# A change to a kernel

A Trainium2 kernel in raw Bass. Each change is traced through the code before it is run; then its result is given, and at the end why.

## The inputs

From the reference program:

~~~python
kernel_name = 'mk_vit_tower_d1_tok_img256_r4_9300f0'
~~~

The reference program's inputs, by name, type and shape:

~~~text
x: float32 [4, 1, 1024, 64]
L0_tok_d_gamma_batched: float32 [1024, 1024]
L0_tok_Wq: float32 [64, 64]
L0_tok_bq: float32 [64]
L0_tok_Wk: float32 [64, 64]
L0_tok_bk: float32 [64]
L0_tok_Wv: float32 [64, 64]
L0_tok_bv: float32 [64]
L0_tok_Wo: float32 [64, 64]
L0_tok_bo: float32 [64]
L0_tok_prelu_a: float32 []
L0_attn_Wx: float32 [64, 128]
L0_attn_bx: float32 [128]
L0_attn_Wbc: float32 [64, 256]
L0_attn_bbc: float32 [256]
L0_attn_Wd: float32 [64, 128]
L0_attn_bd: float32 [128]
L0_attn_Wy: float32 [128, 64]
L0_attn_by: float32 [64]
L0_ffn_gate_w: float32 [64, 16]
L0_ffn_gate_b: float32 [16]
L0_ffn_w1: float32 [16, 64, 128]
L0_ffn_w2: float32 [16, 64, 128]
L0_ffn_w3: float32 [16, 128, 64]
~~~

## The kernel

This version passes the check below. Parts that the changes do not touch are left out, as marked.

~~~python
from contextlib import ExitStack
import concourse.bass as bass
from concourse import mybir
F32 = mybir.dt.float32
BF16 = mybir.dt.bfloat16
I32 = mybir.dt.int32
ALU = mybir.AluOpType
ACT = mybir.ActivationFunctionType
AX_X = mybir.AxisListType.X
PE_ENGINE = mybir.EngineType.PE
SP_ENGINE = mybir.EngineType.SP
P = 128
NB, T, D = 4, 1024, 64
CH = 128
NE, HID = 16, 128
HALVES, UNITS = 2, 4
LAST = UNITS - 1
BH = NB // HALVES
CW = T // 2
JT = T // P
UT = BH * CW // P
TT = UT // BH
STEPS = JT
ALL_STEPS = UNITS * STEPS
PARTS = UNITS - 1
OWN, SHARED = NE, 2 * UT
BLOCKS = OWN + SHARED
GB = 4
PAIRS = GB // 2
GROUPS = BLOCKS // GB
OWN_GROUPS = OWN // GB
SHARED_GROUPS = SHARED // GB
ROUTED = PARTS * GROUPS
DENSE = 2 * NE
ALL_GROUPS = ROUTED + DENSE
EPS = 1e-5
LAST_TILES = 4
COMBINES = UT // LAST_TILES
D0, X0, B0, C0, SSMCOLS = 0, 128, 256, 384, 512
BK, BQ, BX, BB, BC, BD, PRELU, BO, BY, NVEC = 0, 1, 2, 3, 4, 5, 6, 7, 8, 9
NEG_A, NEG_BO, HALF_BD, NDER = 0, 1, 2, 3
VW, VB, VO, VCOLS = 0, 128, 256, 320
BEAT = {
    "relu": (0, 0), "sq1": (2, 3), "std1": (2, 4), "tanh_table": (9, 6), "turned": (8, 5), "tanh": (11, 7),
    "keep": (11, 7), "half": (26, 21), "sqrt_table": (11, 15), "sq2": (17, 14), "std2": (18, 14),
    "h": (22, 16), "center1": (3, 3), "turn": (6, 6), "d": (7, 7), "x": (9, 8), "b": (10, 9), "c": (13, 11),
    "out": (15, 13), "center2": (17, 14), "turn_h": (21, 15), "count": (24, 17), "owner_row": (31, 21),
    "prelu": (2, 0), "var1": (4, 4), "scale1": (5, 5), "xs": (9, 8), "bx": (10, 9), "scan0": (13, 10),
    "scan1": (13, 10), "read": (13, 11), "residual": (14, 12), "var2": (18, 14), "scale2": (19, 15),
    "logits": (19, 15), "mark0": (21, 15), "one0": (22, 15), "mark1": (22, 16), "one1": (23, 16),
    "place": (24, 17), "slots": (25, 17), "spread": (26, 17), "owners": (32, 22), "weights": (30, 22),
    "x_turn": (0, 17), "dispatch": (0, 23),
}
ROUTING = ("count", "owner_row", "place", "slots", "spread", "owners")
MIX_LAG = 1
PV_LAG = 3
UB = 2 * STEPS
BEATS = UNITS * UB - 2 + PV_LAG + max(last for _, last in BEAT.values()) + 1
PROJ1_BEATS = {5: "V", 7: "K0", 8: "Q0", 9: "K1", 10: "Q1"}
GATE_W_BEAT = 12
SLOT_BUFS = 4
ACT_BUFS = 3
RES_LAG = 3
STORE_LAG = 7
LATE_PARTS = (2,)
FFN_BEAT = 65
FFN_RATES = (2, 2, 2, 2, 2, 2, 2, 1, 2, 3, 1, 2, 2, 1, 3, 3, 4, 4, 3, 3, 3, 1, 3, 1)
POOL_ORDER = ("s0", "s1", "s2", "g0", "g1", "g2")
PIECES = 4
WEIGHT_BUFS = 4
RES_BUFS = 4
COMBINE_AFTER = (ROUTED + 4, ROUTED + 8, ROUTED + 14, ROUTED + 19, ROUTED + 25, ALL_GROUPS)
WARM = 50
WARM2 = 20
def unit_end(u):
    return UB * (u + 1) - 2 + PV_LAG
def due(name, m):
    return [u for u in range(UNITS) if m - unit_end(u) == BEAT[name][u == LAST] and not (u == LAST and name in ROUTING)]
def expert_pieces_at(m):
    k = m - FFN_BEAT
    if not 0 <= k < len(FFN_RATES):
        return []
    first = sum(FFN_RATES[:k])
    return [divmod(i, PIECES) for i in range(first, first + FFN_RATES[k])]
EARLY_PIECES = sum(len(expert_pieces_at(m)) for m in range(BEATS))
def out_order():
    order = []
    routed = [("routed", r, m) for r in range(PARTS) for m in range(COMBINES)]
    for n in range(ALL_GROUPS + 1):
        if n > ROUTED and (n - ROUTED) % NE == 0:
            order.append(("dense", LAST, (n - ROUTED) // NE - 1))
        order += [part for part, after in zip(routed, COMBINE_AFTER) if after == n]
    return order
OUT_ORDER = out_order()
def build_layer(nc, xT, dgT, wqk, vecs, wssm, wgate, rows, wvo, wy, w12, w3, out):
    with ExitStack() as ctx:
        def sb(name, shape, dt=F32):
            return ctx.enter_context(nc.sbuf_tensor(name, shape, dt))
        def sem(name):
            return ctx.enter_context(nc.semaphore(name))
        slots_dram = [nc.dram_tensor(f"slots{r}", [BLOCKS * P, D], F32).ap() for r in range(PARTS)]
        results_dram = [nc.dram_tensor(f"results{r}", [BLOCKS * P, D], F32).ap() for r in range(PARTS)]
        xs = sb("xs", [P, HALVES, T])
        kq = sb("kq", [P, HALVES, 2, T])
        dg = sb("dg", [P, 2, JT, CW])
        v = sb("v", [P, HALVES, JT, BH, D])
        mixed = sb("mixed", [P, 2, BH, CW])
        hT = sb("hT", [P, 2, CW])
# ... lines 109 to 130 left out
        w12_sb = sb("w12_sb", [P, NE, 2 * HID])
        w12_shared = sb("w12_shared", [P, WEIGHT_BUFS, PAIRS, 2 * HID])
        w3_sb = sb("w3_sb", [P, NE * D])
# ... lines 134 to 137 left out
        ident = sb("ident", [P, P])
        center_m = sb("center_m", [P, P])
        before = sb("before", [P, P], BF16)
# ... lines 141 to 164 left out
        slots = sb("slots", [P, SLOT_BUFS, GB, D])
        slots_t = sb("slots_t", [P, 2, PAIRS, P])
        silu = sb("silu", [P, 2, 2, PAIRS * P])
        act = sb("act", [P, ACT_BUFS, 2, PAIRS * P])
        res = sb("res", [P, RES_BUFS, GB, D])
        back_v = sb("back_v", [P, PARTS, UT, 2, D])
        nT2 = sb("nT2", [P, CW])
        dispatch = sb("dispatch", [P, 2, UT, NE])
        scaled = sb("scaled", [P, GB, D])
        ring = ctx.enter_context(nc.psum_tensor("ring", [P, 4, CW], F32))
        acc = ctx.enter_context(nc.psum_tensor("acc", [P, CW], F32))
        side = ctx.enter_context(nc.psum_tensor("side", [P, 2, CW], F32))
        turn = ctx.enter_context(nc.psum_tensor("turn", [P, CW], F32))
        ld_wqk, ld_vec, ld_wvo, ld_small, ld_w3 = (sem(f"ld_{n}") for n in ("wqk", "vec", "wvo", "small", "w3"))
        ld_w12 = sem("ld_w12")
# ... lines 180 to 187 left out
        scores_done, mixed_done, pv_done = sem("scores_done"), sem("mixed_done"), sem("pv_done")
# ... lines 189 to 200 left out
        h2_done, h_done = sem("h2_done"), sem("h_done")
        chosen_done, count_done, count_read = sem("chosen_done"), sem("count_done"), sem("count_read")
        slot_done, owner_done = sem("slot_done"), sem("owner_done")
        spread_done, owner_row = sem("spread_done"), sem("owner_row")
# ... lines 205 to 207 left out
        sturned, sin_done = sem("sturned"), sem("sin_done")
        hid_done, silu_done, act_done = sem("hid_done"), sem("silu_done"), sem("act_done")
        res_done, res_read = sem("res_done"), sem("res_read")
        stored = [sem(f"stored{i}") for i in range(RES_BUFS)]
        gathered = [sem(f"gathered{i}") for i in range(PARTS * COMBINES)]
        x_turned, nT2_done = sem("x_turned"), sem("nT2_done")
        dispatch_done, sum_read, summed = sem("dispatch_done"), sem("sum_read"), sem("summed")
        combined = sem("combined")
        out_done = sem("out_done")
        dve_step = sem("dve_step")
        block = ctx.enter_context(nc.Block())
        def unit_of(u):
            return u // 2, u % 2
        def load_of_dg(th, j):
            return ld_dg[4 * th + j // 2]
        def rows_b(b):
            return slice(b * D, (b + 1) * D)
        slots_bank = acc[:, 0:PAIRS * P]
        def result_bank(n):
            bank = turn if n >= ROUTED and (n - ROUTED) % 2 else acc
            return bank[:, 0:GB * D]
        def own_expert(block):
            return NE - 1 - block
        def hidden_banks(n):
            return ring[:, 2 * (n % 2):2 * (n % 2) + 2, :]
        def tiles(bank):
            return bank.rearrange("p (i d) -> p i d", d=D)
        KQ_ORDER = ("K0", "Q0", "K1", "Q1")
        def kq_bank(hh, name):
            if hh == 0:
                return side[:, 0 if name[0] == "K" else 1, :]
            return {"K0": turn[:, :], "Q0": side[:, 0, :], "K1": side[:, 1, :], "Q1": turn[:, :]}[name]
        def v_bank(hh, c):
            return (turn[:, :], acc[:, :])[c] if hh == 0 else side[:, c, :]
        def kq_part(hh, name):
            c = int(name[1])
            return kq[:, hh, 0 if name[0] == "K" else 1, c * CW:(c + 1) * CW]
        @block.sync
        def _(sp):
            def load_x(hh, c):
                sp.dma_start(xs[:, hh, c * CW:(c + 1) * CW],
                             xT[hh * BH:(hh + 1) * BH, :, c * CW:(c + 1) * CW].rearrange("b d t -> (b d) t")
                             ).then_inc(ld_x[hh][c], 16)
            def load_dg(th, jj):
                sp.dma_start(dg[:, th, 2 * jj:2 * jj + 2, :],
                             dgT[2 * jj * P:(2 * jj + 2) * P, th * CW:(th + 1) * CW]
                             .rearrange("(a p) t -> p a t", p=P)).then_inc(ld_dg[4 * th + jj], 16)
            sp.dma_start(wqk_sb[:, :], wqk).then_inc(ld_wqk, 16)
            load_x(0, 0)
            sp.dma_start(wvo_sb, wvo).then_inc(ld_wvo, 16)
# ... lines 258 to 274 left out
            for r in (0, D):
                sp.dma_start(w12_sb[r:r + D, :, :], w12.rearrange("(e d) c -> d e c", d=D)).then_inc(ld_w12, 16)
            sp.dma_start(w3_sb[:, :], w3).then_inc(ld_w3, 16)
            def load_slots(n):
                r, g = divmod(n, GROUPS)
                if g == 0:
                    sp.wait_ge(scattered[r], 16 * 2 * UT)
                if n >= SLOT_BUFS:
                    sp.wait_ge(sturned, n - SLOT_BUFS + 1)
                sp.dma_start(slots[:, n % SLOT_BUFS, :, :],
                             slots_dram[r][g * GB * P:(g + 1) * GB * P, :]
                             .rearrange("(n p) c -> p n c", p=P)).then_inc(ld_slots[n % SLOT_BUFS], 16)
            def load_weights(r, i):
                if i == 0:
                    sp.wait_ge(owner_done, r + 1)
                k = r * SHARED_GROUPS + i
                _, owner = nc.values_load_multi_w_load_instructions(
                    owner_i[0:1, k * GB:(k + 1) * GB], engines=[SP_ENGINE], min_val=0, max_val=NE - 1,
                    skip_runtime_bounds_check_because="the owner of a block is at most NE - 1")
                if r >= 1:
                    sp.wait_ge(hid_done, (r - 1) * GROUPS + OWN_GROUPS + i + 1)
                for j in range(GB):
                    sp.dma_start(w12_shared[rows_b(j % 2), k % WEIGHT_BUFS, j // 2, :],
                                 w12[bass.ds(owner[j] * D, D), :]).then_inc(ld_shared[k % WEIGHT_BUFS], 16)
            def store_results(n):
                r, g = divmod(n, GROUPS)
                sp.wait_ge(res_read, n + 1)
                sp.dma_start(results_dram[r][g * GB * P:(g + 1) * GB * P, :]
                             .rearrange("(n p) d -> p n d", p=P), res[:, n % RES_BUFS]).then_inc(stored[n % RES_BUFS], 16)
            n_stored = 0
            for n in range(ROUTED):
                r, g = divmod(n, GROUPS)
                behind = RES_LAG + 1 if g == 0 and r in LATE_PARTS else STORE_LAG
                while n_stored <= n - behind:
                    store_results(n_stored)
                    n_stored += 1
                load_slots(n)
                if 1 <= g <= SHARED_GROUPS:
                    load_weights(r, g - 1)
            for n in range(n_stored, ROUTED):
                store_results(n)
            def out_tiles(r, i0, n_tiles, b):
                hh, c = unit_of(r)
                t0, nt = c * TT + i0 // BH, n_tiles // BH
                sp.dma_start(
                    out[hh * BH + b, t0 * P:(t0 + nt) * P, :].rearrange("(t p) d -> p t d", p=P),
                    h[:, r, i0:i0 + n_tiles, :].rearrange("p (t b) d -> p t b d", b=BH)[:, :, b, :]).then_inc(out_done, 16)
            done = 0
            for kind, r, m in OUT_ORDER:
                if kind == "routed":
                    done += 1
                    sp.wait_ge(combined, done)
                else:
                    sp.wait_ge(summed, (m + 1) * NE)
                for b in range(BH):
                    out_tiles(r, m * LAST_TILES, LAST_TILES, b)
            sp.wait_ge(out_done, 16 * BH * len(OUT_ORDER))
        @block.gpsimd
        def _(pool):
            n = [0]
            def link(ins):
                n[0] += 1
                ins.then_inc(consts_pool, 1)
                pool.wait_ge(consts_pool, n[0])
# ... lines 339 to 359 left out
            def scatter(r):
                pool.wait_ge(zeroed, 16 * PARTS)
                pool.wait_ge(norm_done[1], r + 1)
                pool.wait_ge(slot_done, r + 1)
                for i in range(UT):
                    for k in range(2):
                        pool.indirect_dma_start(
                            out=slots_dram[r], out_offset=bass.IndirectOffsetOnAxis(ap=slot_i[:, r, k, i:i + 1], axis=0),
                            in_=n2[:, r % 2, i, :], in_offset=None).then_inc(scattered[r], 16)
            def gather(r):
                for i in range(RES_BUFS):
                    pool.wait_ge(stored[i], 16 * ((r + 1) * GROUPS // RES_BUFS))
                for i in range(UT):
                    for k in range(2):
                        pool.indirect_dma_start(
                            out=back_v[:, r, i, k, :], out_offset=None, in_=results_dram[r],
                            in_offset=bass.IndirectOffsetOnAxis(ap=slot_i[:, r, k, i:i + 1], axis=0)
                        ).then_inc(gathered[r * COMBINES + i // LAST_TILES], 16)
# ... lines 378 to 380 left out
        def _(s):
            def take_kq(hh, name):
                n = 4 * hh + KQ_ORDER.index(name)
                s.wait_ge(kq_proj, n + 1)
                col = BK if name[0] == "K" else BQ
                s.activation(kq_part(hh, name), kq_bank(hh, name), ACT.Identity, bias=vec[:, col:col + 1]).then_inc(kq_done, 1)
            def relus(u):
                s.wait_ge(pv_done, (u + 1) * STEPS)
                if u >= 1:
                    s.wait_ge(c_done, u)
                if u >= 2:
                    s.wait_ge(h2_done, u - 1)
                s.activation(hT[:, u % 2, :], acc[:, :], ACT.Relu, bias=vec[:, BO:BO + 1]).then_inc(relu_done, 1)
                s.activation(relu_neg[:, :], acc[:, :], ACT.Relu, scale=-1.0, bias=der[:, NEG_BO:NEG_BO + 1]).then_inc(relu_done, 1)
            def norm_squares(which, u):
                s.wait_ge(cen_done[which], u + 1)
                if which == 0 and u >= 1:
                    s.wait_ge(var_done[1], u)
                if which == 1:
                    s.wait_ge(var_done[0], u + 1)
                bank = (turn[:, :], side[:, 1, :])[which]
                s.activation(squares[:, :, :].rearrange("p i d -> p (i d)"), bank, ACT.Square).then_inc(squared[which], 1)
            def norm_std(which, u):
                s.wait_ge(var_done[which], u + 1)
                s.activation(stats[:, which, 1, :], stats[:, which, 0, :], ACT.Sqrt, scale=1.0 / D,
                             bias=eps[:, 0:1]).then_inc(std_done[which], 1)
            def load_table(u, n, func):
                s.activation(spare[:, 4 * u + n:4 * u + n + 1], eps[:, :], func)
            def take_turned(u):
                s.wait_ge(turned, u + 1)
                s.activation(nT[:, :], turn[:, :], ACT.Copy).then_inc(nT_done, 1)
            def take_d(u):
                s.wait_ge(d_done, u + 1)
                if u >= 1:
                    s.wait_ge(wy_done, u)
                    s.wait_ge(scan_done, 2 * u)
                s.activation(tnh[:, :, :], side[:, :, :], ACT.Tanh, scale=0.5, bias=der[:, HALF_BD:HALF_BD + 1]).then_inc(tanh_done, 1)
                s.wait_ge(tanh_done, u + 1)
                s.activation(drive[:, :, :], tnh[:, :, :], ACT.Copy, scale=0.5, bias=0.5).then_inc(sig_done, 1)
            def take_keep(u):
                s.activation(keep[:, :, :], tnh[:, :, :], ACT.Copy, scale=-0.5, bias=0.5).then_inc(keep_done, 1)
            def take_h(u):
                s.wait_ge(h2_done, u + 1)
                s.activation(h[:, u].rearrange("p i d -> p (i d)"), side[:, 1, :], ACT.Copy).then_inc(h_done, 1)
            def take_x(u):
                s.wait_ge(x_turned, 1)
                s.activation(nT2[:, :], side[:, 0, :], ACT.Copy).then_inc(nT2_done, 1)
            def half_tanhs(u):
                s.wait_ge(diff_done, u + 1)
                s.activation(half_tanh[:, u], diff[:, u], ACT.Tanh, scale=0.5).then_inc(half_done, 1)
            def take_slots(n):
                s.wait_ge(sturned, n + 1)
                if n >= 2:
                    s.wait_ge(hid_done, n - 1)
                s.activation(slots_t[:, n % 2].rearrange("p n c -> p (n c)"), slots_bank, ACT.Copy).then_inc(sin_done, 1)
            def silus(n):
                s.wait_ge(hid_done, n + 1)
                if n >= 2:
                    s.wait_ge(act_done, n - 1)
                s.activation(silu[:, n % 2], hidden_banks(n)[:, :, 0:PAIRS * P], ACT.Silu).then_inc(silu_done, 1)
            def take_result(n):
                s.wait_ge(res_done, n + 1)
                if n >= RES_BUFS:
                    s.wait_ge(stored[n % RES_BUFS], 16 * (n // RES_BUFS))
                s.activation(res[:, n % RES_BUFS].rearrange("p n d -> p (n d)"), result_bank(n), ACT.Copy).then_inc(res_read, 1)
            def expert_piece(n, piece):
                if piece == 0 and n < ROUTED:
                    take_slots(n)
                if piece == 2 and RES_LAG <= n < ROUTED + RES_LAG:
                    take_result(n - RES_LAG)
                if piece == 3 and 1 <= n <= ALL_GROUPS:
                    silus(n - 1)
            s.wait_ge(consts_pool, 1)
            s.activation(spare[:, 0:1], ones_f[:, :], ACT.Tanh)
            s.wait_ge(ld_vec, 16)
            s.wait_ge(der_done, 1)
            for name in KQ_ORDER:
                take_kq(0, name)
            s.wait_ge(consts, 1)
            for m in range(BEATS):
# ... lines 461 to 480 left out
                for u in due("tanh", m):
                    take_d(u)
                for u in due("half", m):
                    half_tanhs(u)
                if LAST in due("x_turn", m):
                    take_x(LAST)
                for u in due("keep", m):
                    take_keep(u)
                for u in due("sqrt_table", m):
                    load_table(u, 3, ACT.Sqrt)
                for n, piece in expert_pieces_at(m):
                    expert_piece(n, piece)
            for piece_no in range(EARLY_PIECES, (ALL_GROUPS + RES_LAG) * PIECES):
                expert_piece(*divmod(piece_no, PIECES))
        @block.tensor
        def _(pe):
            def warm_up(n):
                for i in range(n):
                    pe.matmul(ring[:, 0, 0:P], ones[:, :], ones[:, :], start=True, stop=True)
            def project_kq(hh, name):
# ... lines 501 to 503 left out
                if hh == 0 and c == 1:
                    pe.wait_ge(kq_done, 1 if name == "K1" else 2)
                if hh == 1 and name == "K0":
                    pe.wait_ge(v_done, 1)
# ... lines 508 to 513 left out
                pe.matmul(kq_bank(hh, name), wqk_sb[:, w0:w0 + P], xs[:, hh, c * CW:(c + 1) * CW],
                          start=True, stop=True).then_inc(kq_proj, 1)
            def project_v(hh, c):
                pe.wait_ge(wv_done, 2 if c == 0 else 3)
                if hh == 1:
                    pe.wait_ge(kq_done, 4)
                pe.wait_ge(ld_x[hh][c], 16)
                for j in range(JT // 2):
                    x0 = c * CW + j * P
                    mm = pe.matmul(v_bank(hh, c)[:, j * P:(j + 1) * P], xs[:, hh, x0:x0 + P], wv[:, :], start=True, stop=True)
                mm.then_inc(v_proj, 1)
# ... lines 525 to 554 left out
            def center1(u):
                pe.wait_ge(prelu_done, u + 1)
                if u == 0:
                    pe.wait_ge(kq_done, 8)
                else:
                    pe.wait_ge(nT_done, u)
                if u >= 2:
                    pe.wait_ge(owner_done, u - 1)
                for t in range(TT):
                    mm = pe.matmul(turn[:, t * P:(t + 1) * P], hT[:, u % 2, t * P:(t + 1) * P], center_m[:, :],
                                   start=True, stop=True)
                mm.then_inc(cen_done[0], 1)
            def turn_norm(u):
                pe.wait_ge(norm_done[0], u + 1)
                rows_ = n1[:, :, :].rearrange("p (t b) d -> p t (b d)", b=BH)
                for t in range(TT):
                    mm = pe.transpose(turn[:, t * P:(t + 1) * P], rows_[:, t, :], ident[:, :])
                mm.then_inc(turned, 1)
            def product(col, done):
                for b in range(BH):
                    mm = pe.matmul(side[:, b, :], wssm_sb[rows_b(b), col:col + CH], nT[rows_b(b), :], start=True, stop=True)
                mm.then_inc(done, 1)
            def product_d(u):
                pe.wait_ge(nT_done, u + 1)
                if u == 0:
                    pe.wait_ge(ld_small, 64)
                    pe.wait_ge(kq_done, 8)
                    pe.wait_ge(gate_w_done, 1)
                else:
                    pe.wait_ge(logits_done, u)
                    pe.wait_ge(h_done, u)
                product(D0, d_done)
            def product_x(u):
                pe.wait_ge(tanh_done, u + 1)
                product(X0, x_done)
            def product_b(u):
                pe.wait_ge(xs_done, u + 1)
                product(B0, b_done)
            def product_c(u):
                pe.wait_ge(bx_done, u + 1)
                product(C0, c_done)
            def ssm_out(u):
                pe.wait_ge(read_done, u + 1)
                for b in range(BH):
                    mm = pe.matmul(side[rows_b(b), 0, :], wy_sb[:, :], read[:, b, :], start=True, stop=True)
                mm.then_inc(wy_done, 1)
            def center2(u):
                pe.wait_ge(hT2_done, u + 1)
                for t in range(TT):
                    mm = pe.matmul(side[:, 1, t * P:(t + 1) * P], hT[:, u % 2, t * P:(t + 1) * P], center_m[:, :],
                                   start=True, stop=True)
                mm.then_inc(cen_done[1], 1)
                for t in range(TT):
                    mm = pe.matmul(side[:, 0, t * 2 * NE:(t + 1) * 2 * NE], hT[:, u % 2, t * P:(t + 1) * P], gate_w[:, :],
                                   start=True, stop=True)
                mm.then_inc(raw_done, 1)
            def turn_h(u):
                pe.wait_ge(norm_done[1], u + 1)
                for t in range(TT):
                    mm = pe.transpose(side[:, 1, t * P:(t + 1) * P], hT[:, u % 2, t * P:(t + 1) * P], ident[:, :])
                mm.then_inc(h2_done, 1)
            def count(u):
                pe.wait_ge(chosen_done, u + 1)
                pe.wait_ge(nT_done, min(u + 2, UNITS))
                picked = chosen[:, :, :].rearrange("p i e -> p (i e)")
                n = UT * NE
                pe.matmul(turn[:, 0:n + NE], before[:, :], picked, start=True, stop=False)
                for i in range(1, UT + 1):
                    mm = pe.matmul(turn[:, i * NE:n + NE], ones[:, :], picked[:, 0:n + NE - i * NE], start=False, stop=i == UT)
                mm.then_inc(count_done, 1)
            def owner_rows(u):
                pe.wait_ge(spread_done, u + 1)
                pe.matmul(turn[0:1, 256:256 + SHARED], owner_col[:, :], ident[0:SHARED, 0:SHARED], start=True, stop=True).then_inc(owner_row, 1)
            owner = {}
            def turn_slots(n):
                if n == 0:
                    pe.wait_ge(relu_done, 2 * UNITS)
                if n >= RES_LAG + 1:
                    pe.wait_ge(res_read, n - RES_LAG)
                pe.wait_ge(ld_slots[n % SLOT_BUFS], 16 * (n // SLOT_BUFS + 1))
                if n >= 1:
                    pe.wait_ge(sin_done, n)
                for q in range(PAIRS):
                    mm = pe.transpose(slots_bank[:, q * P:(q + 1) * P],
                                      slots[:, n % SLOT_BUFS, 2 * q:2 * q + 2, :].rearrange("p n d -> p (n d)"), ident[:, :])
                mm.then_inc(sturned, 1)
            def turn_x(u):
                pe.wait_ge(norm_done[1], u + 1)
                pe.wait_ge(logits_done, u + 1)
                rows_ = n2[:, u % 2].rearrange("p (t b) d -> p t (b d)", b=BH)
                for t in range(TT):
                    mm = pe.transpose(side[:, 0, t * P:(t + 1) * P], rows_[:, t, :], ident[:, :])
                mm.then_inc(x_turned, 1)
# ... lines 648 to 674 left out
            def result(n):
# ... lines 676 to 678 left out
                else:
                    pe.wait_ge(res_read, n)
                pe.wait_ge(act_done, n + 1)
                pe.wait_ge(sin_done, min(n + RES_LAG + 1, ROUTED))
                for k in range(GB):
                    e = own_expert(g * GB + k) if g < OWN_GROUPS else owner[n][k]
                    w = w3_sb[:, e * D:(e + 1) * D] if g < OWN_GROUPS else w3_sb[:, bass.ds(e * D, D)]
                    mm = pe.matmul(result_bank(n)[:, k * D:(k + 1) * D], act[:, n % ACT_BUFS, k % 2, k // 2 * P:(k // 2 + 1) * P],
                                   w, start=True, stop=True)
                mm.then_inc(res_done, 1)
            def hidden_dense(n):
                c, e = divmod(n - ROUTED, NE)
                if n == ROUTED:
                    pe.wait_ge(nT2_done, 1)
                pe.wait_ge(act_done, n - 1)
                for part in range(2):
                    for b in range(BH):
                        mm = pe.matmul(hidden_banks(n)[:, b, part * PAIRS * P:(part + 1) * PAIRS * P],
                                       w12_sb[rows_b(b), e, part * HID:(part + 1) * HID],
                                       nT2[rows_b(b), c * PAIRS * P:(c + 1) * PAIRS * P], start=True, stop=True)
                mm.then_inc(hid_done, 1)
            def result_dense(n):
                d = n - ROUTED
                e = d % NE
                pe.wait_ge(act_done, n + 1)
                if d == 0:
                    pe.wait_ge(res_read, ROUTED)
                if d == 1:
                    pe.wait_ge(nT_done, UNITS)
                    pe.wait_ge(owner_done, PARTS)
                if d >= 2:
                    pe.wait_ge(sum_read, d - 1)
                for k in range(GB):
                    mm = pe.matmul(result_bank(n)[:, k * D:(k + 1) * D], act[:, n % ACT_BUFS, k % 2, k // 2 * P:(k // 2 + 1) * P],
                                   w3_sb[:, e * D:(e + 1) * D], start=True, stop=True)
                mm.then_inc(res_done, 1)
            def expert_piece(n, piece):
                if piece == 0 and n < ROUTED:
                    turn_slots(n)
                if piece in (1, 3) and 1 <= n <= ROUTED:
                    hidden(n - 1, piece // 2)
                if piece == 1 and ROUTED < n <= ALL_GROUPS:
                    hidden_dense(n - 1)
                if piece == 2 and n >= RES_LAG:
                    (result if n < ROUTED + RES_LAG else result_dense)(n - RES_LAG)
            pe.wait_ge(consts_pool, 2)
            warm_up(WARM)
            pe.wait_ge(ld_wvo, 16)
            pe.matmul(acc[:, 0:D], wvo_sb[:, VW:VW + P], wvo_sb[:, VO:VO + D], start=True, stop=True)
            pe.matmul(acc[:, D:2 * D], wvo_sb[:, VB:VB + P], wvo_sb[:, VO:VO + D], start=True, stop=True).then_inc(wvo_done, 1)
            warm_up(WARM2)
            project_kq(0, "K0")
# ... lines 731 to 737 left out
            for m in range(BEATS):
# ... lines 739 to 748 left out
                if m == GATE_W_BEAT:
                    pe.wait_ge(ld_small, 64)
                    pe.wait_ge(kq_done, 6)
                    pe.matmul(side[:, 0, 0:2 * NE], center_m[:, :], wgate_sb[:, :], start=True, stop=True).then_inc(cg_done, 1)
                for u in due("count", m):
                    count(u)
                for u in due("owner_row", m):
                    owner_rows(u)
                for u in due("center2", m):
                    center2(u)
                for u in due("turn_h", m):
                    turn_h(u)
                if LAST in due("x_turn", m):
                    turn_x(LAST)
                for u in due("center1", m):
                    center1(u)
                for u in due("turn", m):
                    turn_norm(u)
                for u in due("d", m):
                    product_d(u)
                for u in due("x", m):
# ... lines 770 to 781 left out
        def _(dve):
            steps = [0]
            def link(ins):
                steps[0] += 1
                ins.then_inc(dve_step, 1)
                dve.wait_ge(dve_step, steps[0])
            def row_of(r, n):
                return r[:, :].unsqueeze(1).broadcast_to([P, n, r.shape[1]])
            def take_v(hh, c):
                dve.wait_ge(v_proj, 2 * hh + c + 1)
                dve.tensor_tensor(v[:, hh, c * JT // 2:(c + 1) * JT // 2].rearrange("p j b d -> p (j b) d"),
                                  tiles(v_bank(hh, c)), row_of(row_v, JT), ALU.add).then_inc(v_done, 1)
            def mix(step):
                u, j = divmod(step, STEPS)
                if u < 2 and j % 2 == 0:
                    dve.wait_ge(load_of_dg(u, j), 16)
                dve.wait_ge(scores_done, step + 1)
                if step >= 2:
                    dve.wait_ge(pv_done, step - 1)
                r = 2 * (step % 2)
                dve.tensor_tensor(mixed[:, step % 2], ring[:, r:r + 2, :],
                                  dg[:, u % 2, j, :].unsqueeze(1).broadcast_to([P, BH, CW]), ALU.mult).then_inc(mixed_done, 1)
            def prelu(u):
                dve.wait_ge(relu_done, 2 * u + 2)
                dve.scalar_tensor_tensor(out=hT[:, u % 2, :], in0=relu_neg[:, :], scalar=der[:, NEG_A:NEG_A + 1],
                                         in1=hT[:, u % 2, :], op0=ALU.mult, op1=ALU.add).then_inc(prelu_done, 1)
            def norm_var(which, u):
                dve.wait_ge(squared[which], u + 1)
                dve.tensor_reduce(stats[:, which, 0, :], squares[:, :, :], AX_X, ALU.add).then_inc(var_done[which], 1)
            def norm_scale(which, u):
                dve.wait_ge(std_done[which], u + 1)
                link(dve.reciprocal(stats[:, which, 2, :], stats[:, which, 1, :]))
                if which == 0 and u >= 1:
                    dve.wait_ge(turned, u)
                if which == 1 and u >= 2:
                    dve.wait_ge(scattered[u - 2], 16 * 2 * UT)
                bank, dst = ((turn[:, :], n1[:, :, :]), (side[:, 1, :], n2[:, u % 2]))[which]
                dve.tensor_tensor(dst, tiles(bank), stats[:, which, 2, :].unsqueeze(2).broadcast_to([P, UT, D]),
                                  ALU.mult).then_inc(norm_done[which], 1)
            def ssm_xs(u):
                dve.wait_ge(x_done, u + 1)
                dve.wait_ge(sig_done, u + 1)
                dve.scalar_tensor_tensor(out=drive[:, :, :], in0=side[:, :, :], scalar=vec[:, BX:BX + 1], in1=drive[:, :, :],
                                         op0=ALU.add, op1=ALU.mult).then_inc(xs_done, 1)
            def ssm_bx(u):
                dve.wait_ge(b_done, u + 1)
                dve.wait_ge(xs_done, u + 1)
                dve.scalar_tensor_tensor(out=drive[:, :, :], in0=side[:, :, :], scalar=vec[:, BB:BB + 1], in1=drive[:, :, :],
                                         op0=ALU.add, op1=ALU.mult).then_inc(bx_done, 1)
            def ssm_scan(u, b):
                dve.wait_ge(bx_done, u + 1)
                dve.wait_ge(keep_done, u + 1)
                if u >= 2:
                    dve.wait_ge(read_done, u - 1)
                start = 0.0 if u % 2 == 0 else state[:, b, 0, CW - 1:CW]
                dve.tensor_tensor_scan(state[:, b, u % 2, :], keep[:, b, :], drive[:, b, :], start,
                                       ALU.mult, ALU.add).then_inc(scan_done, 1)
            def ssm_read(u):
                dve.wait_ge(c_done, u + 1)
                dve.wait_ge(scan_done, 2 * u + 2)
                dve.scalar_tensor_tensor(out=read[:, :, :], in0=side[:, :, :], scalar=vec[:, BC:BC + 1],
                                         in1=state[:, :, u % 2, :], op0=ALU.add, op1=ALU.mult).then_inc(read_done, 1)
            def residual(u):
                dve.wait_ge(wy_done, u + 1)
                dve.scalar_tensor_tensor(out=hT[:, u % 2, :], in0=side[:, 0, :], scalar=vec[:, BY:BY + 1], in1=hT[:, u % 2, :],
                                         op0=ALU.add, op1=ALU.add).then_inc(hT2_done, 1)
            def take_logits(u):
                dve.wait_ge(raw_done, u + 1)
                raw = side[:, 0, 0:UT * NE].rearrange("p (i e) -> p i e", e=NE)
                link(dve.tensor_tensor(logits[:, :, :], raw, stats[:, 1, 2, :].unsqueeze(2).broadcast_to([P, UT, NE]), ALU.mult))
                dve.tensor_tensor(logits[:, :, :], logits[:, :, :], row_of(row, UT), ALU.add).then_inc(logits_done, 1)
            full = [P, UT, NE]
            def choose_marks(u, k):
                if k == 0:
                    dve.wait_ge(logits_done, u + 1)
                link(dve.tensor_reduce(best[:, k], logits[:, :, :], AX_X, ALU.max))
                link(dve.tensor_tensor(mark[:, :, :], logits[:, :, :], best[:, k].unsqueeze(2).broadcast_to(full), ALU.is_equal))
                link(dve.tensor_tensor(mark[:, :, :], mark[:, :, :], rank_of[:, :].unsqueeze(1).broadcast_to(full), ALU.mult))
# ... lines 860 to 882 left out
            def give_slots(u):
                dve.wait_ge(count_read, u + 1)
                link(dve.tensor_tensor(found[:, :, :, :], top[:, :, :, :],
                                       slot[:, :, :].unsqueeze(1).broadcast_to([P, 2, UT, NE]), ALU.mult))
                link(dve.tensor_reduce(slot_f[:, :, :], found[:, :, :, :], AX_X, ALU.add))
                dve.scalar_tensor_tensor(out=slot_i[:, u], in0=r_b[:, :, :], scalar=float(P), in1=slot_f[:, :, :],
                                         op0=ALU.mult, op1=ALU.add).then_inc(slot_done, 1)
            def spread(u):
                link(dve.tensor_tensor(is_past[:, :], first_slot[0:SHARED, :], block_at[:, :], ALU.is_le))
                if u >= 1:
                    dve.wait_ge(owner_row, u)
                dve.tensor_reduce(owner_col[:, :], is_past[:, :], AX_X, ALU.add).then_inc(spread_done, 1)
            def owners(u):
                dve.wait_ge(owner_row, u + 1)
                dve.tensor_scalar(owner_i[:, u * SHARED:(u + 1) * SHARED], turn[0:1, 256:256 + SHARED], -1.0, None,
                                  ALU.add).then_inc(owner_done, 1)
            def weights(u):
                dve.wait_ge(half_done, u + 1)
                for k in range(2):
                    link(dve.tensor_scalar(weight[:, u, :, k], half_tanh[:, u], 0.5 - k, 0.5, ALU.mult, ALU.add))
            def gated(n):
                dve.wait_ge(silu_done, n + 1)
                if n >= ACT_BUFS:
                    dve.wait_ge(res_done, n - ACT_BUFS + 1)
                dve.tensor_tensor(act[:, n % ACT_BUFS], hidden_banks(n)[:, :, PAIRS * P:2 * PAIRS * P], silu[:, n % 2],
                                  ALU.mult).then_inc(act_done, 1)
            def dispatches(u):
                for k in range(2):
                    link(dve.tensor_tensor(dispatch[:, k], top[:, k], weight[:, u, :, k].unsqueeze(2).broadcast_to(full), ALU.mult))
                dve.tensor_tensor(dispatch[:, 0], dispatch[:, 0], dispatch[:, 1], ALU.add).then_inc(dispatch_done, 1)
            def add_dense(n):
                d = n - ROUTED
                c, e = divmod(d, NE)
                i = slice(c * GB, (c + 1) * GB)
                dve.wait_ge(res_done, n + 1)
                if d == 0:
                    dve.wait_ge(dispatch_done, 1)
                    dve.wait_ge(h_done, LAST + 1)
                if d >= 1:
                    dve.wait_ge(summed, d)
                dve.tensor_tensor(scaled[:, :, :], result_bank(n).rearrange("p (i d) -> p i d", d=D),
                                  dispatch[:, 0, i, e:e + 1].broadcast_to([P, GB, D]), ALU.mult).then_inc(sum_read, 1)
                dve.wait_ge(sum_read, d + 1)
                dve.tensor_tensor(h[:, LAST, i], h[:, LAST, i], scaled[:, :, :], ALU.add).then_inc(summed, 1)
            def expert_piece(n, piece):
                if piece == 3 and 1 <= n <= ALL_GROUPS:
                    gated(n - 1)
                if piece == 2 and n >= ROUTED + RES_LAG:
                    add_dense(n - RES_LAG)
                if piece == 2 and n >= RES_LAG:
                    for i, after in enumerate(COMBINE_AFTER):
                        if after == n - RES_LAG + 1:
                            combine(*divmod(i, COMBINES))
            def combine(r, m):
                i = slice(m * LAST_TILES, (m + 1) * LAST_TILES)
                dve.wait_ge(gathered[r * COMBINES + m], 16 * 2 * LAST_TILES)
                dve.wait_ge(h_done, r + 1)
                got = back_v[:, r, i]
                link(dve.tensor_tensor(got, got, weight[:, r, i, :].unsqueeze(3).broadcast_to([P, LAST_TILES, 2, D]), ALU.mult))
                link(dve.tensor_tensor(h[:, r, i], h[:, r, i], got[:, :, 0, :], ALU.add))
                dve.tensor_tensor(h[:, r, i], h[:, r, i], got[:, :, 1, :], ALU.add).then_inc(combined, 1)
            dve.wait_ge(ld_vec, 16)
            link(dve.tensor_scalar(der[:, NEG_A:NEG_BO + 1], vec[:, PRELU:BO + 1], -1.0, None, ALU.mult))
            dve.tensor_scalar(der[:, HALF_BD:HALF_BD + 1], vec[:, BD:BD + 1], 0.5, None, ALU.mult).then_inc(der_done, 1)
            dve.wait_ge(der_done, 1)
            dve.wait_ge(wvo_done, 1)
            dve.wait_ge(consts_pool, 3)
            dve.tensor_copy(wv[0:D, 0:D], acc[0:D, 0:D]).then_inc(wv_done, 1)
            dve.tensor_copy(wv[D:P, D:P], acc[D:P, 0:D]).then_inc(wv_done, 1)
            dve.tensor_copy(row_v[:, :], acc[:, D:2 * D]).then_inc(wv_done, 1)
            dve.wait_ge(wv_done, 3)
            take_v(0, 0)
# ... lines 955 to 1009 left out
def kernel(**inputs):
# ... lines 1011 to 1013 left out
    def a(name):
        return np.asarray(inputs[name])
    def both(m):
        return np.concatenate([m, m], axis=0)
    def diagonal(m):
        z = np.zeros_like(m)
        return np.concatenate([np.concatenate([m, z], axis=1), np.concatenate([z, m], axis=1)], axis=0)
# ... lines 1021 to 1039 left out
    args = [nc.dram_tensor(k, m.shape, mybir.dt.from_np(m.dtype), kind="ExternalInput").ap() for k, m in arrays.items()]
    out = nc.dram_tensor("out", (NB, T, D), F32, kind="ExternalOutput").ap()
# ... lines 1042 to 1045 left out
~~~

## The check

Each version is built for the chip and then run in the instruction-level simulator with its race detector on. The run must end, and the outputs must be finite and agree with the reference within bounds. A version can fail by a data race, a semaphore race, a deadlock, NaN or inf, wrong values, a read of memory that it has not written, or a refusal by the build. The simulator fills memory that was never written with NaN and refuses most reads of bytes that still belong to an earlier tile.

## Change 1, to the kernel above

~~~diff
--- before.py
+++ after.py
@@ -49,9 +49,9 @@
     "scan1": (13, 10), "read": (13, 11), "residual": (14, 12), "var2": (18, 14), "scale2": (19, 15),
     "logits": (19, 15), "mark0": (21, 15), "one0": (22, 15), "mark1": (22, 16), "one1": (23, 16),
     "place": (24, 17), "slots": (25, 17), "spread": (26, 17), "owners": (32, 22), "weights": (30, 22),
-    "x_turn": (0, 17), "dispatch": (0, 23),
+    "x_turn": (0, 17), "dispatch": (0, 23), "given_turn": (0, 23),
 }
-ROUTING = ("count", "owner_row", "place", "slots", "spread", "owners")
+ROUTING = ("turn_h", "h", "count", "owner_row", "place", "slots", "spread", "owners")
 MIX_LAG = 1
 PV_LAG = 3
 UB = 2 * STEPS
@@ -64,11 +64,16 @@
 STORE_LAG = 7
 LATE_PARTS = (2,)
 FFN_BEAT = 65
-FFN_RATES = (2, 2, 2, 2, 2, 2, 2, 1, 2, 3, 1, 2, 2, 1, 3, 3, 4, 4, 3, 3, 3, 1, 3, 1)
+FFN_RATES = (2, 3, 3, 2, 3, 3, 2, 3, 3, 2, 3, 3, 2, 3, 3, 2, 3, 3, 2, 3, 3, 2, 3, 3)
 POOL_ORDER = ("s0", "s1", "s2", "g0", "g1", "g2")
 PIECES = 4
 WEIGHT_BUFS = 4
 RES_BUFS = 4
+GIVEN_LOADS = 4
+GIVEN_AT = ROUTED - 6
+WEIGH_FROM = ROUTED - 1
+END_AT = (ROUTED + NE + RES_LAG, ALL_GROUPS - 1 + RES_LAG)
+TURN_AT = (END_AT[0] + 1, END_AT[1])
 COMBINE_AFTER = (ROUTED + 4, ROUTED + 8, ROUTED + 14, ROUTED + 19, ROUTED + 25, ALL_GROUPS)
 WARM = 50
 WARM2 = 20
@@ -87,8 +92,8 @@
     order = []
     routed = [("routed", r, m) for r in range(PARTS) for m in range(COMBINES)]
     for n in range(ALL_GROUPS + 1):
-        if n > ROUTED and (n - ROUTED) % NE == 0:
-            order.append(("dense", LAST, (n - ROUTED) // NE - 1))
+        if n + RES_LAG - 1 in END_AT:
+            order.append(("dense", LAST, END_AT.index(n + RES_LAG - 1)))
         order += [part for part, after in zip(routed, COMBINE_AFTER) if after == n]
     return order
 OUT_ORDER = out_order()
@@ -99,6 +104,7 @@
         def sem(name):
             return ctx.enter_context(nc.semaphore(name))
         slots_dram = [nc.dram_tensor(f"slots{r}", [BLOCKS * P, D], F32).ap() for r in range(PARTS)]
+        given_dram = nc.dram_tensor("given", [BH, NE, CW], F32).ap()
         results_dram = [nc.dram_tensor(f"results{r}", [BLOCKS * P, D], F32).ap() for r in range(PARTS)]
         xs = sb("xs", [P, HALVES, T])
         kq = sb("kq", [P, HALVES, 2, T])
@@ -170,7 +176,9 @@
         back_v = sb("back_v", [P, PARTS, UT, 2, D])
         nT2 = sb("nT2", [P, CW])
         dispatch = sb("dispatch", [P, 2, UT, NE])
-        scaled = sb("scaled", [P, GB, D])
+        given_t = sb("given_t", [NE, BH, CW])
+        sum_t = sb("sum_t", [P, 2, CW // 2])
+        weighed = dg[:, :, :, :].rearrange("p a j t -> p (a j) t")
         ring = ctx.enter_context(nc.psum_tensor("ring", [P, 4, CW], F32))
         acc = ctx.enter_context(nc.psum_tensor("acc", [P, CW], F32))
         side = ctx.enter_context(nc.psum_tensor("side", [P, 2, CW], F32))
@@ -211,7 +219,9 @@
         stored = [sem(f"stored{i}") for i in range(RES_BUFS)]
         gathered = [sem(f"gathered{i}") for i in range(PARTS * COMBINES)]
         x_turned, nT2_done = sem("x_turned"), sem("nT2_done")
-        dispatch_done, sum_read, summed = sem("dispatch_done"), sem("sum_read"), sem("summed")
+        dispatch_done, given_turned, given_done = sem("dispatch_done"), sem("given_turned"), sem("given_done")
+        given_stored, ld_given, weighed_done = sem("given_stored"), [sem(f"ld_given{i}") for i in range(GIVEN_LOADS)], sem("weighed_done")
+        sum_done, sum_turned, summed = sem("sum_done"), sem("sum_turned"), sem("summed")
         combined = sem("combined")
         out_done = sem("out_done")
         dve_step = sem("dve_step")
@@ -224,8 +234,9 @@
             return slice(b * D, (b + 1) * D)
         slots_bank = acc[:, 0:PAIRS * P]
         def result_bank(n):
-            bank = turn if n >= ROUTED and (n - ROUTED) % 2 else acc
-            return bank[:, 0:GB * D]
+            return acc[:, 0:GB * D]
+        def sum_bank(c):
+            return (turn, acc)[c][:, 0:CW // 2]
         def own_expert(block):
             return NE - 1 - block
         def hidden_banks(n):
@@ -301,6 +312,18 @@
                 sp.wait_ge(res_read, n + 1)
                 sp.dma_start(results_dram[r][g * GB * P:(g + 1) * GB * P, :]
                              .rearrange("(n p) d -> p n d", p=P), res[:, n % RES_BUFS]).then_inc(stored[n % RES_BUFS], 16)
+            def spread_given():
+                sp.wait_ge(given_done, 1)
+                for b in range(BH):
+                    sp.dma_start(given_dram[b], given_t[:, b, :]).then_inc(given_stored, 16)
+                sp.wait_ge(given_stored, 16 * BH)
+                sp.wait_ge(mixed_done, ALL_STEPS)
+                ne = NE // GIVEN_LOADS
+                for i in range(GIVEN_LOADS):
+                    for b in range(BH):
+                        sp.dma_start(weighed[rows_b(b), i * ne:(i + 1) * ne, :],
+                                     given_dram[b, i * ne:(i + 1) * ne, :].unsqueeze(0).broadcast_to([D, ne, CW])
+                                     ).then_inc(ld_given[i], 16)
             n_stored = 0
             for n in range(ROUTED):
                 r, g = divmod(n, GROUPS)
@@ -311,6 +334,8 @@
                 load_slots(n)
                 if 1 <= g <= SHARED_GROUPS:
                     load_weights(r, g - 1)
+                if n == GIVEN_AT:
+                    spread_given()
             for n in range(n_stored, ROUTED):
                 store_results(n)
             def out_tiles(r, i0, n_tiles, b):
@@ -325,7 +350,7 @@
                     done += 1
                     sp.wait_ge(combined, done)
                 else:
-                    sp.wait_ge(summed, (m + 1) * NE)
+                    sp.wait_ge(summed, m + 1)
                 for b in range(BH):
                     out_tiles(r, m * LAST_TILES, LAST_TILES, b)
             sp.wait_ge(out_done, 16 * BH * len(OUT_ORDER))
@@ -425,6 +450,12 @@
             def take_x(u):
                 s.wait_ge(x_turned, 1)
                 s.activation(nT2[:, :], side[:, 0, :], ACT.Copy).then_inc(nT2_done, 1)
+            def take_given(u):
+                s.wait_ge(given_turned, 1)
+                s.activation(given_t[:, :, :], side[0:NE, :, :], ACT.Copy).then_inc(given_done, 1)
+            def take_sum(c):
+                s.wait_ge(sum_turned, c + 1)
+                s.activation(h[:, LAST, c * GB:(c + 1) * GB].rearrange("p i d -> p (i d)"), side[:, c, 0:GB * D], ACT.Copy).then_inc(summed, 1)
             def half_tanhs(u):
                 s.wait_ge(diff_done, u + 1)
                 s.activation(half_tanh[:, u], diff[:, u], ACT.Tanh, scale=0.5).then_inc(half_done, 1)
@@ -450,6 +481,8 @@
                     take_result(n - RES_LAG)
                 if piece == 3 and 1 <= n <= ALL_GROUPS:
                     silus(n - 1)
+                if piece == 3 and n in TURN_AT:
+                    take_sum(TURN_AT.index(n))
             s.wait_ge(consts_pool, 1)
             s.activation(spare[:, 0:1], ones_f[:, :], ACT.Tanh)
             s.wait_ge(ld_vec, 16)
@@ -484,6 +517,8 @@
                     half_tanhs(u)
                 if LAST in due("x_turn", m):
                     take_x(LAST)
+                if LAST in due("given_turn", m):
+                    take_given(LAST)
                 for u in due("keep", m):
                     take_keep(u)
                 for u in due("sqrt_table", m):
@@ -686,32 +721,44 @@
                     mm = pe.matmul(result_bank(n)[:, k * D:(k + 1) * D], act[:, n % ACT_BUFS, k % 2, k // 2 * P:(k // 2 + 1) * P],
                                    w, start=True, stop=True)
                 mm.then_inc(res_done, 1)
+            def turn_given(u):
+                pe.wait_ge(dispatch_done, 1)
+                pe.wait_ge(nT2_done, 1)
+                for b in range(BH):
+                    for t in range(TT):
+                        mm = pe.transpose(side[0:NE, b, t * P:(t + 1) * P], dispatch[:, 0, t * BH + b, :], ident[:, :])
+                mm.then_inc(given_turned, 1)
             def hidden_dense(n):
                 c, e = divmod(n - ROUTED, NE)
-                if n == ROUTED:
-                    pe.wait_ge(nT2_done, 1)
+                if c == 0:
+                    pe.wait_ge(weighed_done, e + 1)
                 pe.wait_ge(act_done, n - 1)
+                cols = slice(c * PAIRS * P, (c + 1) * PAIRS * P)
                 for part in range(2):
                     for b in range(BH):
+                        x = weighed[rows_b(b), e, cols] if part else nT2[rows_b(b), cols]
                         mm = pe.matmul(hidden_banks(n)[:, b, part * PAIRS * P:(part + 1) * PAIRS * P],
-                                       w12_sb[rows_b(b), e, part * HID:(part + 1) * HID],
-                                       nT2[rows_b(b), c * PAIRS * P:(c + 1) * PAIRS * P], start=True, stop=True)
+                                       w12_sb[rows_b(b), e, part * HID:(part + 1) * HID], x, start=True, stop=True)
                 mm.then_inc(hid_done, 1)
             def result_dense(n):
-                d = n - ROUTED
-                e = d % NE
+                c, e = divmod(n - ROUTED, NE)
                 pe.wait_ge(act_done, n + 1)
-                if d == 0:
-                    pe.wait_ge(res_read, ROUTED)
-                if d == 1:
+                if c == 0 and e == 0:
                     pe.wait_ge(nT_done, UNITS)
                     pe.wait_ge(owner_done, PARTS)
-                if d >= 2:
-                    pe.wait_ge(sum_read, d - 1)
-                for k in range(GB):
-                    mm = pe.matmul(result_bank(n)[:, k * D:(k + 1) * D], act[:, n % ACT_BUFS, k % 2, k // 2 * P:(k // 2 + 1) * P],
-                                   w3_sb[:, e * D:(e + 1) * D], start=True, stop=True)
+                if c == 1 and e == 0:
+                    pe.wait_ge(res_read, ROUTED)
+                for b in range(BH):
+                    mm = pe.matmul(sum_bank(c)[rows_b(b), :], w3_sb[:, e * D:(e + 1) * D], act[:, n % ACT_BUFS, b, :],
+                                   start=e == 0, stop=e == NE - 1)
                 mm.then_inc(res_done, 1)
+            def turn_sum(c):
+                pe.wait_ge(sum_done, c + 1)
+                if c == 0:
+                    pe.wait_ge(given_done, 1)
+                for t in range(PAIRS):
+                    mm = pe.transpose(side[:, c, t * P:(t + 1) * P], sum_t[:, c, t * P:(t + 1) * P], ident[:, :])
+                mm.then_inc(sum_turned, 1)
             def expert_piece(n, piece):
                 if piece == 0 and n < ROUTED:
                     turn_slots(n)
@@ -721,6 +768,8 @@
                     hidden_dense(n - 1)
                 if piece == 2 and n >= RES_LAG:
                     (result if n < ROUTED + RES_LAG else result_dense)(n - RES_LAG)
+                if piece == 3 and n in TURN_AT:
+                    turn_sum(TURN_AT.index(n))
             pe.wait_ge(consts_pool, 2)
             warm_up(WARM)
             pe.wait_ge(ld_wvo, 16)
@@ -760,6 +809,8 @@
                     turn_h(u)
                 if LAST in due("x_turn", m):
                     turn_x(LAST)
+                if LAST in due("given_turn", m):
+                    turn_given(LAST)
                 for u in due("center1", m):
                     center1(u)
                 for u in due("turn", m):
@@ -910,25 +961,20 @@
                 for k in range(2):
                     link(dve.tensor_tensor(dispatch[:, k], top[:, k], weight[:, u, :, k].unsqueeze(2).broadcast_to(full), ALU.mult))
                 dve.tensor_tensor(dispatch[:, 0], dispatch[:, 0], dispatch[:, 1], ALU.add).then_inc(dispatch_done, 1)
-            def add_dense(n):
-                d = n - ROUTED
-                c, e = divmod(d, NE)
-                i = slice(c * GB, (c + 1) * GB)
-                dve.wait_ge(res_done, n + 1)
-                if d == 0:
-                    dve.wait_ge(dispatch_done, 1)
-                    dve.wait_ge(h_done, LAST + 1)
-                if d >= 1:
-                    dve.wait_ge(summed, d)
-                dve.tensor_tensor(scaled[:, :, :], result_bank(n).rearrange("p (i d) -> p i d", d=D),
-                                  dispatch[:, 0, i, e:e + 1].broadcast_to([P, GB, D]), ALU.mult).then_inc(sum_read, 1)
-                dve.wait_ge(sum_read, d + 1)
-                dve.tensor_tensor(h[:, LAST, i], h[:, LAST, i], scaled[:, :, :], ALU.add).then_inc(summed, 1)
+            def weigh(e):
+                dve.wait_ge(ld_given[e // (NE // GIVEN_LOADS)], 16 * BH)
+                dve.wait_ge(nT2_done, 1)
+                dve.tensor_tensor(weighed[:, e, :], weighed[:, e, :], nT2[:, :], ALU.mult).then_inc(weighed_done, 1)
+            def end_sum(c):
+                dve.wait_ge(res_done, ROUTED + (c + 1) * NE)
+                dve.tensor_tensor(sum_t[:, c, :], sum_bank(c), hT[:, LAST % 2, c * CW // 2:(c + 1) * CW // 2], ALU.add).then_inc(sum_done, 1)
             def expert_piece(n, piece):
                 if piece == 3 and 1 <= n <= ALL_GROUPS:
                     gated(n - 1)
-                if piece == 2 and n >= ROUTED + RES_LAG:
-                    add_dense(n - RES_LAG)
+                if piece == 3 and n >= WEIGH_FROM and n - WEIGH_FROM < NE:
+                    weigh(n - WEIGH_FROM)
+                if piece == 3 and n in END_AT:
+                    end_sum(END_AT.index(n))
                 if piece == 2 and n >= RES_LAG:
                     for i, after in enumerate(COMBINE_AFTER):
                         if after == n - RES_LAG + 1:
~~~

### Trace

1. The diff, in order.
- BEAT gains `given_turn` (0, 23). ROUTING gains `turn_h` and `h`, so LAST skips both. FFN_RATES is now the pattern 2,3,3.
- New constants: GIVEN_LOADS, GIVEN_AT, WEIGH_FROM, END_AT, TURN_AT. OUT_ORDER places the dense entries by a new condition.
- New memory: `given_dram`, `given_t`, `sum_t`, and `weighed` as a view of `dg`. `scaled` goes. New semaphores replace `sum_read`, and `summed` changes meaning.
- `result_bank` is always `acc`; `sum_bank(c)` is `turn` or `acc`.
- SP: `spread_given`, and a smaller `summed` wait. ACT: `take_given`, `take_sum`. PE: `turn_given`, `turn_sum`, a new `hidden_dense` and `result_dense`. DVE: `weigh`, `end_sum`; `add_dense` goes.

2. Constants. UT = 8, TT = 4, GROUPS = 8, ROUTED = 24, ALL_GROUPS = 56. GIVEN_AT = 18, WEIGH_FROM = 23, END_AT = (43, 58), TURN_AT = (44, 58). unit_end(3) = 65, so BEATS = 89 and the last beat is 88, where `given_turn` falls. FFN_RATES sums to 64, so the beats issue pieces 0 to 63, n = 0..15. The tail runs to n = 58, which includes TURN_AT[1].

3. Does anything wait for the skipped h2_done and h_done of LAST? `relus` waits h2_done up to 2, `product_d` waits h_done up to 3, and `combine` waits r + 1 ≤ 3. Units 0 to 2 supply these. The wait for LAST + 1 was in `add_dense`, which is removed. Closed.

4. Can the faster rates block? Piece 63 is n = 15, so slots 0..15 are enough. For r = 1, slot_done 2 comes at beat 33 + 25 = 58 and owner_done 2 at 65, while n = 12 starts at piece 48, beat 83. For r = 2, SP at n = 16 first stores up to 12 and needs res_read 13, which is ACT's piece 62 in beat 88. Nothing up to piece 63 needs load_slots(16), so there is no cycle.

5. Beat 88. PE `turn_given` waits dispatch_done 1 and nT2_done 1. The latter is from beat 82. ACT `take_given` waits PE, and both precede their pieces. DVE's dispatch is at beat 88 too. If it came after DVE's pieces 61 to 63, `gated(14)` would wait for a silu behind `take_given` and close a cycle. The DVE loop order is in omitted lines; no printed line shows such a placement.

6. `turn_given` on PSUM. It writes side[0:16, b, :]. Bank 0 was last read by `take_x`, covered by nT2_done. Bank 1 was last read by `norm_scale(1, 3)`, covered by norm_done[1] ≥ 4 in `turn_x`. Each input is [128, 16] and each output [16, 128], over 2 × 4 tiles, which fills exactly what `take_given` reads. Index t*BH + b matches the tile order of `h`.

7. `spread_given` runs in SP's iteration 18. given_t is stored after given_done; given_stored ≥ 32 is full completion of both stores before the loads read DRAM. `dg` has 2 × 8 × 512 elements per partition, exactly NE × CW. Its last reader is `mix`, closed by mixed_done ≥ 32. The old loads into it were all waited by DVE in units 0 and 1. A broadcast source is legal by the Trainium skill's DMA page, which lets a source repeat.
Does SP's stop at 18 starve the others? given_done needs beat 88 only. PE needs load_slots(19) later. At n = 20, SP stores 13, wanting res_read 14, from ACT at n = 16. `take_result(17)` at n = 20 gets that store. No cycle.

8. `weigh(e)` runs at n = 23..38. It waits ld_given[e // 4] ≥ 32, two DMAs of 16, one semaphore per pair; no partial count is used. nT2_done is also waited. All operands are fp32 SBUF starting at partition 0. First trip e = 0 at n = 23 piece 3; its reader `hidden_dense(24)` is at n = 25 piece 1 and waits weighed_done 1. Last: e = 15 at n = 38, read at n = 40. For c = 1 no wait is made, but PE has already seen 16. The removed nT2_done wait is replaced by the one in `turn_given`.

9. Mathematics. Part 0 is gate times nT2; part 1 is up times nT2 weighted per token. The weight varies by token, not by feature, so the linear up product is scaled by it. silu(gate) times that, then w3, equals the old weighted result. Rows of `weighed` carry weight of image b on rows_b(b), as nT2 does.

10. `result_dense` accumulates. lhsT is w3 [128, 64], moving is act [128, 256], output sum_bank(c)[rows_b(b)], [64, 256], 1 KiB within one bank. Two groups are open in one bank with start at e = 0 each. Does the second start clear the first's bits? The Trainium skill's PSUM page says clearing covers the quadrants written; b = 0 uses quadrants 0 and 1, b = 1 uses 2 and 3. Independent. Both use all rows, so there is no row-tile conflict.

11. Does anything else write those banks meanwhile? turn: n = 24..39 runs after nT_done 4 and owner_done 3, so `take_turned` and `owners` have read it; the count reader precedes `owners` on DVE. Nothing writes turn afterwards. acc: dense c = 1 is issued from n = 43; the last routed result is issued at n = 26, read by res_read 24, which is waited. Slot reads are covered by sin_done 24 in `result`. The removed res_read wait at the first dense group concerned acc only, and the new group uses turn.

12. act reuse: `gated(n)` waits res_done n - 2, and res_done still rises once per group. ring reuse: act_done n - 1 stays.

13. `end_sum(0)` at n = 43 waits res_done 40; `result_dense(39)` is issued at n = 42. `end_sum(1)` at n = 58 piece 3 waits 56; `result_dense(55)` is at n = 58 piece 2. It reads hT[:, 1], rows (b d), 256 columns, the same layout as the sum. The residual write is ordered by hT2_done, PE, then res_done. There is only one PSUM input.

14. `turn_sum(0)` at n = 44 waits sum_done 1 and given_done 1, so side is free. `turn_sum(1)` follows `end_sum(1)`, which waits only on piece 2. It writes side bank 1, not the bank 0 that `take_sum(0)` reads. `take_sum(c)` moves 256 columns, i = 2t + b locally, into tiles 4c..4c+3. No earlier write to h[:, LAST] is needed.

15. Output order: dense entries fall at n = 41 and 56, with combines at 28, 32, 38, 43, 49, 56. SP waits summed 1, then 2; the final combine is issued at n = 58 piece 2. Every wait is reachable, and out_done still counts 8 entries.

16. Space: SBUF grows by 4096 + 2048 - 1024 = 5120 bytes per partition. The total cannot be formed from the printed lines. PSUM is unchanged at 8 banks, and about nine semaphores are added.

17. Weighing. No fault follows from the printed lines. The riskiest new access is the overwrite of `dg` as `weighed`, closed by `sp.wait_ge(mixed_done, ALL_STEPS)` and the per-chunk ld_given waits. The residual doubts are the DVE position of dispatch in beat 88 and the space total. The forecast is that the check passes.

Verdict before the run: it passes the check (chance of passing: 85 in 100).

### Result

The version passed the check.

## Why change 1 passed

A near version deadlocked:

~~~text
DeadlockException: Deadlock detected!
simulate(): machine quiescent with 22 timeline(s) still parked — deadlock:
  Core 0: ACT waits for PE, PE waits for ACT.
  Core 0: ACT is stuck at I-1145 (Activation, kernel.py:411): turned (Sem149) is 3 and must be >= 4. PE I-2056 (Matmult, kernel.py:571) would add 1, but comes 12 instructions after I-2042, where PE is stuck.
  Core 0: PE is stuck at I-2042 (Matmult, kernel.py:686): sin_done (Sem185) is 5 and must be >= 6. ACT I-1148 (Activation, kernel.py:435) would add 1, but comes 2 instructions after I-1145, where ACT is stuck; 18 more instructions would add to it.
[cut]
~~~

From that version to this one (the hunks that bear on the fault; 16 others are left out):

~~~diff
--- before.py
+++ after.py
@@ -65,9 +65,14 @@
 LATE_PARTS = (2,)
 FFN_BEAT = 65
-FFN_RATES = (4, 4, 4, 4, 4, 4, 4, 4, 4, 4, 4, 4, 4, 4, 4, 4, 4, 4, 4, 4, 4, 4, 4, 4)
+FFN_RATES = (2, 3, 3, 2, 3, 3, 2, 3, 3, 2, 3, 3, 2, 3, 3, 2, 3, 3, 2, 3, 3, 2, 3, 3)
 POOL_ORDER = ("s0", "s1", "s2", "g0", "g1", "g2")
 PIECES = 4
 WEIGHT_BUFS = 4
 RES_BUFS = 4
+GIVEN_LOADS = 4
+GIVEN_AT = ROUTED - 6
+WEIGH_FROM = ROUTED - 1
+END_AT = (ROUTED + NE + RES_LAG, ALL_GROUPS - 1 + RES_LAG)
+TURN_AT = (END_AT[0] + 1, END_AT[1])
 COMBINE_AFTER = (ROUTED + 4, ROUTED + 8, ROUTED + 14, ROUTED + 19, ROUTED + 25, ALL_GROUPS)
 WARM = 50
~~~

The place most easily broken is beats 70 and 71 of the last unit. `unit_end(3)` is 65, so ACT's `take_turned(3)` falls in beat 70 (`"turned"` 5), while PE's `turn_norm(3)` falls in beat 71 (`"turn"` 6). Any expert piece PE issues up to beat 70 must not need an ACT piece queued behind `take_turned(3)`.

In the near version `FFN_RATES` is all 4, so beat 70 holds all of n = 5. PE's `result(2)` waits `sin_done` for `min(n + RES_LAG + 1, ROUTED)` = 6. Counting from the printed markers puts its matmul at the reported line. The sixth increment is `take_slots(5)`, two ACT instructions behind the activation that waits `turned` >= 4. That count needs PE's `turn_norm(3)`, still ahead. The message shows exactly this: `sin_done` 5, `turned` 3.

The line that keeps it right is `FFN_RATES = (2, 3, 3, 2, 3, 3, ...`. By beat 69 it has issued pieces 0 to 12, so `take_slots(3)` (piece 12) precedes `take_turned(3)`. Beat 70 holds 13 to 15; its `result(0)` needs `sin_done` only 4.

The rule comes from the code and the message: each engine's program order, crossed by two waits.

On a chip. No chip run of this version is shown, and a pass in the simulator leaves that open.

The trace in hindsight. The waits, banks and counts in steps 6 to 15 recount correctly. Step 4 is incomplete: it asks "Can the faster rates block?" but follows only SP, slots and owners. The ACT and PE order around beats 70 and 71, where the near version fails, is never traced, so its "no cycle" holds without the reason that mattered. Step 5 applied the right kind of test, but to beat 88. It rested on the left-out DVE loop; the pass settles in the simulator that dispatch does not close a cycle there. The pass also settles step 16's space doubt for the build.

To carry over. When a rate table moves pieces between beats, list for each beat where one engine waits on another's later beat which pieces the other engine issues first, and check that none needs work queued behind that wait.
